# A change to a kernel

A Trainium2 kernel in raw Bass. Each change is traced through the code before it is run; then its result is given, and at the end why.

## The inputs

From the reference program:

~~~python
kernel_name = 'mk_prb_d1_jaxref_r8_66ae17'
_drawn_inputs = setup_inputs
def setup_inputs(seed: int=0):
    np.random.seed(seed)
    _w = jnp.asarray
    def _L0_attn_setup():
        import jax, jax.numpy as jnp
        import numpy as np
        HIDDEN = 256
        HEADS = 16
        HEAD_DIM = HIDDEN // HEADS
        NEG = -10000000000.0
        key = jax.random.key(seed)
        k1, k2, k3 = jax.random.split(key, 3)
        x = jax.random.normal(k1, (2, 256, HIDDEN), dtype=jnp.float32)
        w_qkv = jax.random.normal(k2, (HIDDEN, 3 * HIDDEN), dtype=jnp.float32) / np.sqrt(HIDDEN)
        w_out = jax.random.normal(k3, (HIDDEN, HIDDEN), dtype=jnp.float32) / np.sqrt(HIDDEN)
        return {'x': x, 'w_qkv': w_qkv, 'w_out': w_out}
    _L0_attn_in = _L0_attn_setup()
    def _L0_ffn_setup():
        import jax, jax.numpy as jnp
        import numpy as np
        BF16 = jnp.bfloat16
        E4M3 = jnp.float8_e4m3fn
        FEATURES = 256
        HIDDEN = 1024
        B, S = (4, 256)
        def _qdot(x, w, out_dtype=BF16):
            return jnp.dot(x.astype(E4M3), w.astype(E4M3), preferred_element_type=out_dtype)
        key = jax.random.key(seed)
        k1, k2, k3 = jax.random.split(key, 3)
        x = jax.random.normal(k1, (B, S, FEATURES), dtype=BF16)
        w_gating = jax.random.normal(k2, (2, FEATURES, HIDDEN), dtype=jnp.float32) / np.sqrt(FEATURES)
        w_linear = jax.random.normal(k3, (HIDDEN, FEATURES), dtype=jnp.float32) / np.sqrt(HIDDEN)
        return {'x': x, 'w_gating': w_gating, 'w_linear': w_linear}
    _L0_ffn_in = _L0_ffn_setup()
    _d = {'L0_attn_x': _L0_attn_in['x'], 'L0_attn_w_qkv': _L0_attn_in['w_qkv'], 'L0_attn_w_out': _L0_attn_in['w_out'], 'L0_ffn_w_gating': _L0_ffn_in['w_gating'], 'L0_ffn_w_linear': _L0_ffn_in['w_linear']}
    _x0 = _d['L0_attn_x']
    _d['L0_attn_x'] = jax.random.normal(jax.random.fold_in(jax.random.key(seed), 1), (16, 256, 256), dtype=_x0.dtype)
    del _x0
    return _d
def setup_inputs(seed=0):
    import zlib
    import numpy as np
    out = dict(_drawn_inputs(seed))
    spreads = {}
    factors = {}
    for name, (base, spread) in spreads.items():
        noise = np.random.default_rng([zlib.crc32(name.encode()), seed]).standard_normal(out[name].shape)
        drawn = base * np.exp(spread * noise) if base else spread * noise
        out[name] = jnp.asarray(drawn.astype(out[name].dtype))
    for name, factor in factors.items():
        out[name] = (out[name] * factor).astype(out[name].dtype)
    return out
~~~

## The kernel

This version passes the check below. Parts that the changes do not touch are left out, as marked.

~~~python
from contextlib import ExitStack
import concourse.bass as bass
from concourse import mybir
F32 = mybir.dt.float32
F32R = mybir.dt.float32r
BF16 = mybir.dt.bfloat16
FP8 = mybir.dt.float8e4
ALU = mybir.AluOpType
ACT = mybir.ActivationFunctionType
AXIS_X = mybir.AxisListType.X
P = 128
EPS = 1e-5
MASKED = -1e30
def attention_ffn(nc, x, w_qkv, w_out, w_gating, w_linear, out):
    B, S, D = x.shape
    H = 16
    DH = D // H
    HID = w_linear.shape[0]
    KD = D // P
    TILES = B * S // P
    CT = 4
    C = CT * P
    CHUNKS = TILES // CT
    J = HID // P
    QT = S // P
    HG = 4
    G = H // HG
    PAIRS = H // 2
    UNITS = 6
    NB = 4
    ROW = P // 2 - 1
    WARM_UP = 30
    Q_SCALE = DH ** -0.5
    QLO, QHI, KHI, KLO = range(4)
    x_tiles = x.rearrange("b (t p) d -> p (b t) d", p=P)
    out_tiles = out.rearrange("b (t p) d -> b p t d", p=P)
    xt_store = nc.dram_tensor("xt_store", (B, P, 2 * KD, S), F32, kind="Internal").ap()
    ctx = ExitStack()
    with ctx:
        def sb(name, shape, dt):
            return ctx.enter_context(nc.sbuf_tensor(name, shape, dt))
        def sem(name):
            return ctx.enter_context(nc.semaphore(name))
        xres = sb("xres", [P, TILES, D], F32)
        stack = [sb(f"stack{i}", [P, PAIRS, 2, S], F32R) for i in range(NB)]
        arena = sb("arena", [P, UNITS, 2, 512], F32)
        wg_raw = arena[:, :, :, :].rearrange("p n e b -> p (n e b)")[:, 0:2 * KD * HID].rearrange("p (g k n) -> p g k n", g=2, k=KD)
        wl_raw = arena[:, :, :, :].rearrange("p n e b -> p (n e b)")[:, 2 * KD * HID:2 * KD * HID + J * D].rearrange("p (j n) -> p j n", j=J)
        w_raw = sb("w_raw", [P, KD, 4 * D], F32)
        wq_part = sb("wq_part", [P, 2, KD, 4 * D], F32R)
        wg8 = sb("wg8", [P, 2, KD, HID], FP8)
        wl8 = sb("wl8", [P, J, D], FP8)
        xn = sb("xn", [P, CT, D], F32)
        xt_part = sb("xt_part", [P, 2, KD, C], F32R)
        x8 = sb("x8", [P, KD, C], FP8)
        gate = sb("gate", [P, 2, C], BF16)
        act8 = sb("act8", [P, J, C], FP8)
        ffn = sb("ffn", [P, 2, 2, D], BF16)
        stats = sb("stats", [P, CT, 6], F32)
        mean_var = sb("mean_var", [P, CT, 2], F32)
        var_eps = sb("var_eps", [P, CT], F32)
        rstd = sb("rstd", [P, CT], F32)
        minus_half = sb("minus_half", [P, CT], F32)
        ident = sb("ident", [P, P], F32)
        zeros = sb("zeros", [2 * DH, S], F32)
        causal = sb("causal", [P, QT, P], BF16)
        masked = sb("masked", [P, 3, 512], BF16)
        xs = [sb(f"xs{i}", [P, 2, KD, S], F32R) for i in range(2)]
        qk_part = sb("qk_part", [P, 2, 4, S], F32R)
        v_aug = [sb(f"v_aug{i}", [P, QT, H, 2 * DH], F32) for i in range(3)]
        row_max = sb("row_max", [P, 2, QT, H], F32)
        neg_max = sb("neg_max", [H, S], F32R)
        o_raw = w_raw[:, 1, :].rearrange("p (g s) -> p g s", g=G)
        y = [w_raw[:, 0, i * QT * D:(i + 1) * QT * D].rearrange("p (t d) -> p t d", t=QT) for i in range(2)]
        r_den = sb("r_den", [P, QT, H], F32)
        o_norm = xn[:, 0:QT, :]
        ot_part = xt_part[:, :, :, 0:S]
        ps = ctx.enter_context(nc.psum_tensor("ps", [P, 8, 512], F32))
        gate_ps, up_ps, xt_ps = [ps[:, i, :] for i in (0, 1)], [ps[:, i, :] for i in (2, 3)], [ps[:, i, :] for i in (4, 5)]
        max_ps, exp_ps, pv_ps, misc = ps[:, 0:3, :], ps[:, 3:5, :], ps[:, 5, :], ps[:, 6:8, :]
        down_ps = [misc[:, 0, :], misc[:, 1, :]]
        x0_in = [sem(f"x0_in{i}") for i in range(2)]
        x_in = [sem(f"x_in{i}") for i in range(3)]
        wg_in = [sem(f"wg_in{i}") for i in range(2)]
        wl_in, wq_in = sem("wl_in"), sem("wq_in")
        wg_cast = sem("wg_cast")
        wl_cast, wq_scaled, wq_hi_done, wq_split = sem("wl_cast"), sem("wq_scaled"), sem("wq_hi_done"), sem("wq_split")
        const_step, consts = sem("const_step"), sem("consts")
        stats_step, stats_done, eps_added, rstd_done, xn_done = sem("stats_step"), sem("stats_done"), sem("eps_added"), sem("rstd_done"), sem("xn_done")
        xt_ready, xt_hi, x8_done, xt_lo, xt_stored = sem("xt_ready"), sem("xt_hi"), sem("x8_done"), sem("xt_lo"), sem("xt_stored")
        gate_ready, up_ready, gelu_done, act_done = sem("gate_ready"), sem("up_ready"), sem("gelu_done"), sem("act_done")
        down_ready, ffn_done, residual_done = sem("down_ready"), sem("ffn_done"), sem("residual_done")
        xs_in = [sem(f"xs_in{i}") for i in range(2)]
        qk_ready = [sem(f"qk_ready{i}") for i in range(2)]
        qk_hi = [sem(f"qk_hi{i}") for i in range(2)]
        qk_lo = [sem(f"qk_lo{i}") for i in range(2)]
        v_ones, stack_zero, stack_ones = sem("v_ones"), sem("stack_zero"), sem("stack_ones")
        v_ready, v_done = sem("v_ready"), sem("v_done")
        stacked = [sem(f"stacked{i}") for i in range(2)]
        max_ready, max_done = sem("max_ready"), sem("max_done")
        maxt_ready, neg_done, neg_in = sem("maxt_ready"), sem("neg_done"), sem("neg_in")
        exp_ready, exp_done, p_masked = sem("exp_ready"), sem("exp_done"), sem("p_masked")
        pv_ready, o_raw_done = sem("pv_ready"), sem("o_raw_done")
        o_ready, den_done, o_norm_done = sem("o_ready"), sem("den_done"), sem("o_norm_done")
        ot_ready, ot_hi, ot_lo = sem("ot_ready"), sem("ot_hi"), sem("ot_lo")
        y_ready, y_done = sem("y_ready"), sem("y_done")
        y_stored = [sem(f"y_stored{i}") for i in range(2)]
        block = ctx.enter_context(nc.Block())
        def ffn_steps(step, project):
            for c in range(CHUNKS):
                step(c, c < CHUNKS - 1, c < CHUNKS - 2)
                if c >= CHUNKS - 3 and c < CHUNKS - 1:
                    project(c - CHUNKS + 3)
        def at(c, n):
            return isinstance(c, int) and c == n
        def by_head(w, which):
            return w.rearrange("p (g j u d) -> p g u d j", g=2, u=2, d=DH) if which < 2 else w
        def by_row(w, which):
            return w.rearrange("p (g u d j) -> p g u d j", g=2, u=2, d=DH) if which < 2 else w
        def settled(eng):
            eng.nop(nofuse=True)
        def has(b):
            return 0 <= b < B
        @block.sync
        def _(sp):
            def load_x(c, n, done):
                sp.dma_start(xres[:, c * CT:(c + n) * CT, :], x_tiles[:, c * CT:(c + n) * CT, :]).then_inc(done, 16)
            for i in range(2):
                half = slice(i * CT // 2, (i + 1) * CT // 2)
                sp.dma_start(xres[:, half, :], x_tiles[:, half, :]).then_inc(x0_in[i], 16)
            for i in range(2):
                sp.dma_start(wg_raw[:, i], w_gating[i].rearrange("(k p) n -> p k n", p=P)).then_inc(wg_in[i], 16)
            load_x(1, 1, x_in[0])
            sp.dma_start(wl_raw, w_linear.rearrange("(j p) n -> p j n", p=P)).then_inc(wl_in, 16)
            load_x(2, 1, x_in[1])
            def store_xt(c):
                sp.wait_ge(xt_lo, KD * (c + 1))
                for i in range(C // S):
                    sp.dma_start(xt_store[bass.ds(c * (C // S) + i, 1)].rearrange("b p k s -> (b p) k s"),
                                 xt_part[:, :, :, i * S:(i + 1) * S].rearrange("p a k s -> p (a k) s").bitcast(F32)
                                 ).then_inc(xt_stored, 16)
            store_xt(0)
            load_x(3, CHUNKS - 3, x_in[2])
            sp.dma_start(w_raw[:, :, 0:3 * D], w_qkv.rearrange("(k p) n -> p k n", p=P)).then_inc(wq_in, 16)
            sp.dma_start(w_raw[:, :, 3 * D:4 * D], w_out.rearrange("(k p) n -> p k n", p=P)).then_inc(wq_in, 16)
            sp.wait_ge(v_ones, 4)
            for i in range(NB):
                sp.dma_start(stack[i][3:P:4, :, :, :].rearrange("p j a s -> p (j a) s").bitcast(F32),
                             zeros[:, :].unsqueeze(1).broadcast_to([2 * DH, 2 * PAIRS, S])).then_inc(stack_zero, 16)
            store_xt(1)
            sp.wait_ge(stack_zero, 16 * NB)
            for i in range(NB):
                sp.dma_start(stack[i][ROW:P:64, :, 1, :].bitcast(F32),
                             v_aug[0][0:2, 0, 0:PAIRS, :].rearrange("p h e -> p (h e)").unsqueeze(1).broadcast_to([2, PAIRS, S])
                             ).then_inc(stack_ones, 16)
            for c in range(2, CHUNKS - 3):
                store_xt(c)
            def load_xs(b):
                if b >= 2:
                    sp.wait_ge(v_ready, b - 1)
                if b == 2:
                    sp.wait_ge(xt_stored, 16 * (B - 4))
                if b == 3:
                    sp.wait_ge(xt_stored, 16 * B)
                sp.dma_start(xs[b % 2][:, :, :, :].rearrange("p a k s -> p (a k) s").bitcast(F32),
                             xt_store[b]).then_inc(xs_in[b % 2], 16)
            def fill_stack(b, g):
                sp.wait_ge(qk_lo[g], b + 1)
                if b >= NB:
                    sp.wait_ge(exp_ready, UNITS * (b - NB) + 3 * (g + 1))
                half = slice(4 * g, 4 * g + 4)
                for slot, parts in enumerate((slice(QHI, KLO), slice(QHI, KLO + 1, 2), slice(QLO, KLO, 2))):
                    sp.dma_start(stack[b % NB][slot:P:4, half, :, :].bitcast(F32),
                                 qk_part[:, g, parts, :].bitcast(F32)).then_inc(stacked[g], 16)
            def place_max(b):
                sp.wait_ge(neg_done, b + 1)
                sp.dma_start(stack[b % NB][ROW:P:64, :, 0, :].bitcast(F32), neg_max[:, :].bitcast(F32)).then_inc(neg_in, 16)
            def store_y(b):
                sp.wait_ge(y_done, b + 1)
                sp.dma_start(out_tiles[b], y[b % 2][:, :, :]).then_inc(y_stored[b % 2], 16)
            sp.wait_ge(xt_stored, 16 * (B - 6))
            load_xs(0)
            load_xs(1)
# ... lines 184 to 187 left out
            load_xs(2)
            sp.wait_ge(stack_ones, 16 * NB)
            for g in range(2):
                fill_stack(1, g)
# ... lines 192 to 203 left out
            for i in range(2):
                sp.wait_ge(y_stored[i], 16 * (B // 2))
        @block.gpsimd
        def _(pool):
            chain = [0]
            def link(ins):
                chain[0] += 1
                ins.then_inc(const_step, 1)
                pool.wait_ge(const_step, chain[0])
            nc.gpsimd.memset(minus_half[:], -0.5)
            nc.gpsimd.memset(ident[:], 0.0)
            link(nc.gpsimd.memset(causal[:], 0.0))
            link(nc.gpsimd.affine_select(ident[:], ident[:], pattern=[[1, P]], compare_op=ALU.not_equal, fill=1.0,
                                         base=0, channel_multiplier=-1))
            nc.gpsimd.affine_select(causal[:, 1, :], causal[:, 1, :], pattern=[[-1, P]], compare_op=ALU.is_ge,
                                    fill=MASKED, base=0, channel_multiplier=1).then_inc(consts, 1)
            def find_rstd(c):
                pool.wait_ge(stats_done, c + 1)
                settled(pool)
                nc.gpsimd.tensor_scalar(var_eps[:], mean_var[:, :, 1], EPS, None, ALU.add).then_inc(eps_added, 1)
                pool.wait_ge(eps_added, c + 1)
                nc.gpsimd.tensor_tensor(rstd[:], var_eps[:], minus_half[:], ALU.pow).then_inc(rstd_done, 1)
            find_rstd(0)
            find_rstd(1)
            def step(c, has_next, has_stats):
                if has_stats:
                    find_rstd(c + 2)
                for i in range(2):
                    pool.wait_ge(ffn_done, 2 * c + i + 1)
                    t = c * CT + 2 * i
                    nc.gpsimd.tensor_tensor(xres[:, bass.ds(t, 2), :], xres[:, bass.ds(t, 2), :], ffn[:, i],
                                            ALU.add).then_inc(residual_done, 1)
                if at(c, 0):
                    pool.wait_ge(wq_in, 32)
                    nc.gpsimd.tensor_scalar(w_raw[:, :, 0:D], w_raw[:, :, 0:D], Q_SCALE, None, ALU.mult).then_inc(wq_scaled, 1)
            ffn_steps(step, lambda b: None)
            def mask(b, n):
                pool.wait_ge(exp_done, UNITS * b + n + 1)
                width = P if n % 3 == 0 else 2 * P
                diag = arena[:, n, :, :].rearrange("p e (h q) -> p (e h) q", q=width)[:, :, 0:P]
                nc.gpsimd.affine_select(diag, diag, pattern=[[0, 1024 // width], [1, P]], compare_op=ALU.is_ge, fill=0.0,
                                        base=0, channel_multiplier=-1).then_inc(p_masked, 1)
            for b in range(B):
                for n in range(UNITS):
                    mask(b, n)
        @block.vector
        def _(dve):
            def tile(c, i):
                return xres[:, bass.ds(c * CT + i, 1), :].rearrange("p a d -> p (a d)")
            def find_stats(c, i):
                if at(c, 0) and i % 2 == 0:
                    dve.wait_ge(x0_in[i // 2], 16)
                elif i == 0 and isinstance(c, int):
                    dve.wait_ge(x_in[min(c, 3) - 1], 16)
                if i == 0 and not isinstance(c, int):
                    dve.wait_ge(x_in[2], 16)
                ins = nc.vector.bn_stats(stats[:, i, :], tile(c, i))
                if i == CT - 1:
                    ins.then_inc(stats_step, 1)
            def aggregate(c):
                dve.wait_ge(stats_step, c + 1)
                settled(dve)
                for i in range(CT):
                    last = nc.vector.bn_aggr(mean_var[:, i, :], stats[:, i, :])
                last.then_inc(stats_done, 1)
            def normalize(c, i):
                if i == 0:
                    dve.wait_ge(rstd_done, c + 1)
                    if not at(c, 0):
                        dve.wait_ge(xt_ready, KD * c)
                ins = nc.vector.tensor_scalar(xn[:, i, :], tile(c, i), mean_var[:, i, 0:1], rstd[:, i:i + 1],
                                              ALU.subtract, ALU.mult)
                if i == CT - 1:
                    ins.then_inc(xn_done, 1)
            def split_xt(c):
                for k in range(KD):
                    dve.wait_ge(xt_hi, KD * c + k + 1)
                    nc.vector.tensor_tensor(xt_part[:, 1, k, :], xt_ps[k][:], xt_part[:, 0, k, :].bitcast(F32),
                                            ALU.subtract).then_inc(xt_lo, 1)
            for i in range(3):
                nc.vector.memset(v_aug[i][:, :, :, :], 1.0).then_inc(v_ones, 1)
            nc.vector.memset(zeros[:, :], 0.0).then_inc(v_ones, 1)
            for i in range(CT):
                find_stats(0, i)
            aggregate(0)
            for i in range(CT):
                normalize(0, i)
            dve.wait_ge(wg_in[1], 16)
            nc.vector.tensor_copy(wg8[:, 1], wg_raw[:, 1], saturate=False).then_inc(wg_cast, 1)
            for i in range(CT):
                find_stats(1, i)
            aggregate(1)
            split_xt(0)
            def step(c, has_next, has_stats):
                for j in range(J):
                    dve.wait_ge(gelu_done, J * c + j + 1)
                    dve.wait_ge(up_ready, J * c + j + 1)
                    settled(dve)
                    nc.vector.tensor_tensor(act8[:, j, :], up_ps[j % 2][:], gate[:, j % 2, :], ALU.mult, saturate=False).then_inc(act_done, 1)
                    if has_next and j < CT:
                        normalize(c + 1, j)
                    if has_stats and j >= CT:
                        find_stats(c + 2, j - CT)
                    if 1 <= c <= 4 and j == 6:
                        cols = slice((c - 1) * D, c * D)
                        dve.wait_ge(wq_hi_done, c)
                        for k in range(KD):
                            last = nc.vector.tensor_tensor(by_row(wq_part[:, 1, k, cols], c - 1), by_head(w_raw[:, k, cols], c - 1),
                                                           by_row(wq_part[:, 0, k, cols].bitcast(F32), c - 1), ALU.subtract)
                        last.then_inc(wq_split, 1)
                if has_next:
                    split_xt(c + 1)
                if has_stats:
                    aggregate(c + 2)
            def split_qk(b, u):
                dve.wait_ge(qk_hi[u], b + 1)
                nc.vector.tensor_tensor(qk_part[:, u, QLO:KLO + 1:3, :], misc[:, 1 - u, :].rearrange("p (a s) -> p a s", a=2),
                                        qk_part[:, u, QHI:KLO, :].bitcast(F32), ALU.subtract).then_inc(qk_lo[u], 1)
            def first_batches(b):
                for g in range(2):
                    split_qk(b, g)
            ffn_steps(step, first_batches)
            def find_max(b, n):
                dve.wait_ge(max_ready, UNITS * b + n + 1)
                heads, qt = (4, 0) if n % 3 == 0 else (2, 1)
                width = 512 // heads
                j0 = n // 3 * 4 + (n % 3 - 1) * 2 if qt else n // 3 * 4
                for u in range(2):
                    place = (2 * (UNITS * b + n) + u) % 3
                    for i in range(heads):
                        col = PAIRS * u + j0 + i
                        last = nc.vector.tensor_tensor_reduce(
                            masked[:, place, i * width:(i + 1) * width], max_ps[:, place, i * width:(i + 1) * width],
                            causal[:, 1 - qt:2, :].rearrange("p a k -> p (a k)"), 1.0, -3e38,
                            ALU.add, ALU.max, row_max[:, b % 2, qt, col:col + 1])
                    last.then_inc(max_done, 1)
            def negate_max(b):
                dve.wait_ge(maxt_ready, b + 1)
                if b >= 1:
                    dve.wait_ge(neg_in, 16 * b)
                nc.vector.tensor_scalar(neg_max[:, :], misc[0:H, 0, 0:S], -1.0, None, ALU.mult).then_inc(neg_done, 1)
            def normalize_o(b):
                o_ps = misc[:, :, :].rearrange("p t (h e) -> p t h e", h=H)
                dve.wait_ge(o_ready, b + 1)
                nc.vector.reciprocal(r_den[:], o_ps[:, :, :, DH]).then_inc(den_done, 1)
                dve.wait_ge(den_done, b + 1)
                nc.vector.tensor_tensor(o_norm[:, :, :].rearrange("p t (h d) -> p (t h) d", h=H),
                                        misc[:, :, :].rearrange("p t (h e) -> p (t h) e", h=H)[:, :, 0:DH],
                                        r_den[:, :, :].rearrange("p t h -> p (t h)").unsqueeze(2).broadcast_to([P, QT * H, DH]),
                                        ALU.mult).then_inc(o_norm_done, 1)
            def split_ot(b):
                dve.wait_ge(ot_hi, b + 1)
                nc.vector.tensor_tensor(ot_part[:, 1], misc[:, 1, :].rearrange("p (c s) -> p c s", c=KD),
                                        ot_part[:, 0].bitcast(F32), ALU.subtract).then_inc(ot_lo, 1)
            def add_y(b):
                dve.wait_ge(y_ready, b + 1)
                if b >= 2:
                    dve.wait_ge(y_stored[b % 2], 16 * (b // 2))
                nc.vector.tensor_tensor(y[b % 2][:, :, :], misc[:, 1, :].rearrange("p (t d) -> p t d", t=QT),
                                        xres[:, b * QT:(b + 1) * QT, :], ALU.add).then_inc(y_done, 1)
            for s in range(B + 4):
                if has(s - 3):
# ... lines 366 to 382 left out
                if has(s - 2):
                    normalize_o(s - 2)
                if has(s):
                    find_max(s, 4)
        @block.scalar
        def _(act):
            act.wait_ge(wg_in[0], 16)
            nc.scalar.copy(wg8[:, 0], wg_raw[:, 0], saturate=False).then_inc(wg_cast, 1)
            def evacuate_xt(c):
                for k in range(KD):
                    act.wait_ge(xt_ready, KD * c + k + 1)
                    settled(act)
                    nc.scalar.copy(x8[:, k, :], xt_ps[k][:], saturate=False).then_inc(x8_done, 1)
                    if k == 0 and not (isinstance(c, int) and c == 0):
                        act.wait_ge(xt_stored, 16 * (C // S) * c)
                    nc.scalar.copy(xt_part[:, 0, k, :], xt_ps[k][:]).then_inc(xt_hi, 1)
            evacuate_xt(0)
            def step(c, has_next, has_stats):
                for j in range(J):
                    act.wait_ge(gate_ready, J * c + j + 1)
                    if j >= 2:
                        act.wait_ge(act_done, J * c + j - 1)
                    nc.scalar.activation(gate[:, j % 2, :], gate_ps[j % 2][:], ACT.Gelu_apprx_tanh).then_inc(gelu_done, 1)
                    if at(c, 0) and j >= J // 2:
                        rows = slice(2 * j - J, 2 * j - J + 2)
                        act.wait_ge(wl_in, 16)
                        nc.scalar.copy(wl8[:, rows, :], wl_raw[:, rows, :], saturate=False).then_inc(wl_cast, 1)
                    if 1 <= c <= 4 and j == 4:
                        if c == 1:
                            act.wait_ge(wq_scaled, 1)
                        cols = slice((c - 1) * D, c * D)
                        for k in range(KD):
                            last = nc.scalar.copy(by_row(wq_part[:, 0, k, cols], c - 1), by_head(w_raw[:, k, cols], c - 1))
                        last.then_inc(wq_hi_done, 1)
                if has_next:
                    evacuate_xt(c + 1)
                for i in range(2):
                    act.wait_ge(down_ready, 2 * c + i + 1)
                    if not (isinstance(c, int) and c == 0):
                        act.wait_ge(residual_done, 2 * c + i - 1)
                    nc.scalar.copy(ffn[:, i], down_ps[i].rearrange("p (t d) -> p t d", t=2)).then_inc(ffn_done, 1)
            def evacuate_qk(b, u):
                act.wait_ge(qk_ready[u], b + 1)
                if b >= 1:
                    act.wait_ge(stacked[u], 48 * b)
                nc.scalar.copy(qk_part[:, u, QHI:KLO, :], misc[:, 1 - u, :].rearrange("p (a s) -> p a s", a=2)).then_inc(qk_hi[u], 1)
            def evacuate_v(b):
                act.wait_ge(v_ready, b + 1)
                if b < 3:
                    act.wait_ge(v_ones, 3)
                else:
                    act.wait_ge(pv_ready, 2 * (b - 2))
                nc.scalar.copy(v_aug[b % 3][:, :, :, 0:DH], misc[:, 0, :].rearrange("p (t h d) -> p t h d", t=QT, h=H)).then_inc(v_done, 1)
            def save_o(b, u):
                act.wait_ge(pv_ready, 2 * b + u + 1)
                if b >= 1:
                    act.wait_ge(o_ready, b)
                nc.scalar.copy(o_raw[:, 2 * u:2 * u + 2, :], pv_ps.rearrange("p (g s) -> p g s", g=2)).then_inc(o_raw_done, 1)
            def exponent(b, n):
                act.wait_ge(exp_ready, UNITS * b + n + 1)
                if b >= 1 and n % 3 == 0:
                    act.wait_ge(pv_ready, 2 * (b - 1) + n // 3 + 1)
                nc.scalar.activation(arena[:, n, :, :], exp_ps, ACT.Exp).then_inc(exp_done, 1)
            def round_ot(b):
                act.wait_ge(ot_ready, b + 1)
                if b == 0:
                    act.wait_ge(xt_stored, 16 * B)
                nc.scalar.copy(ot_part[:, 0], misc[:, 1, :].rearrange("p (c s) -> p c s", c=KD)).then_inc(ot_hi, 1)
            def first_batches(b):
                for g in range(2):
                    evacuate_qk(b, g)
                if b == 0:
                    evacuate_v(0)
# ... lines 456 to 476 left out
                    exponent(s - 1, 2)
        @block.tensor
        def _(pe):
            def transpose_x(c):
                pe.wait_ge(xn_done, c + 1)
                for k in range(KD):
                    if not (isinstance(c, int) and c == 0):
                        pe.wait_ge(xt_lo, KD * (c - 1) + k + 1)
                    for i in range(CT):
                        last = nc.tensor.transpose(xt_ps[k][:, i * P:(i + 1) * P], xn[:, i, k * P:(k + 1) * P], ident[:])
                    last.then_inc(xt_ready, 1)
            pe.wait_ge(consts, 1)
            for i in range(WARM_UP):
                nc.tensor.transpose(gate_ps[0][:, 0:P], ident[:], ident[:])
            transpose_x(0)
            pe.wait_ge(wg_cast, 2)
            def step(c, has_next, has_stats):
                started = not (isinstance(c, int) and c == 0)
                pe.wait_ge(x8_done, KD * (c + 1))
                for j in range(J):
                    if started or j >= 2:
                        pe.wait_ge(gelu_done, J * c + j - 1)
                        settled(pe)
                    for k in range(KD):
                        last = nc.tensor.matmul(gate_ps[j % 2][:], wg8[:, 0, k, j * P:(j + 1) * P], x8[:, k, :],
                                                start=(k == 0), stop=(k == KD - 1))
                    last.then_inc(gate_ready, 1)
                    if started or j >= 2:
                        pe.wait_ge(act_done, J * c + j - 1)
                        settled(pe)
                    for k in range(KD):
                        last = nc.tensor.matmul(up_ps[j % 2][:], wg8[:, 1, k, j * P:(j + 1) * P], x8[:, k, :],
                                                start=(k == 0), stop=(k == KD - 1))
                    last.then_inc(up_ready, 1)
                if has_next:
                    transpose_x(c + 1)
                if not started:
                    pe.wait_ge(wl_cast, J // 2)
                for i in range(2):
                    if c >= CHUNKS - 2:
                        pe.wait_ge(*((v_done, 1) if i == 0 and c == CHUNKS - 2 else (qk_lo[1 - i], c - CHUNKS + 3)))
                    elif started:
                        pe.wait_ge(ffn_done, 2 * (c - 1) + i + 1)
                        settled(pe)
                    for t in range(2):
                        for j in range(J):
                            tok = (2 * i + t) * P
                            if i == t == 0 and j in (0, J - 1):
                                pe.wait_ge(act_done, J * c + (J - 1 if j == 0 else J))
                                settled(pe)
                            last = nc.tensor.matmul(down_ps[i][:, t * D:(t + 1) * D], act8[:, j, tok:tok + P], wl8[:, j, :],
                                                    start=(j == 0), stop=(j == J - 1))
                    last.then_inc(down_ready, 1)
            TERMS = [(a, z, kt) for a, z in ((0, 0), (0, 1), (1, 0)) for kt in range(KD)]
            def project_qk(b, u):
                if u == 0:
                    pe.wait_ge(xs_in[b % 2], 16 * (b // 2 + 1))
                for s in range(2):
                    col = s * D + u * P
                    for i, (a, z, kt) in enumerate(TERMS):
                        last = nc.tensor.matmul(misc[:, 1 - u, s * S:(s + 1) * S], wq_part[:, a, kt, col:col + P],
                                                xs[b % 2][:, z, kt, :], start=(i == 0), stop=(i == len(TERMS) - 1))
                last.then_inc(qk_ready[u], 1)
            def project_v(b):
                for t in range(QT):
                    for i, (a, z, kt) in enumerate(TERMS):
                        last = nc.tensor.matmul(misc[:, 0, t * D:(t + 1) * D], xs[b % 2][:, z, kt, t * P:(t + 1) * P],
                                                wq_part[:, a, kt, 2 * D:3 * D], start=(i == 0), stop=(i == len(TERMS) - 1))
                last.then_inc(v_ready, 1)
            def first_batches(b):
                if b == 0:
                    pe.wait_ge(wq_split, 4)
                for g in range(2):
                    pe.wait_ge(ffn_done, 2 * (CHUNKS - 2 + b) - g)
                    project_qk(b, g)
                if b == 0:
                    pe.wait_ge(qk_lo[1], 1)
                    project_v(0)
# ... lines 555 to 610 left out
            def transpose_max(b):
                pe.wait_ge(max_done, 2 * UNITS * (b + 1))
                for t in range(QT):
                    last = nc.tensor.transpose(misc[0:H, 0, t * P:(t + 1) * P], row_max[:, b % 2, t, :], ident[:])
                last.then_inc(maxt_ready, 1)
            def transpose_o(b):
                pe.wait_ge(o_raw_done, 2 * (b + 1))
                for t in range(QT):
                    for g in range(G):
                        last = nc.tensor.transpose(misc[:, t, g * P:(g + 1) * P], o_raw[:, g, t * P:(t + 1) * P], ident[:])
                last.then_inc(o_ready, 1)
            def transpose_back(b):
                pe.wait_ge(o_norm_done, b + 1)
                for c in range(KD):
                    for t in range(QT):
                        last = nc.tensor.transpose(misc[:, 1, c * S + t * P:c * S + (t + 1) * P],
                                                   o_norm[:, t, c * P:(c + 1) * P], ident[:])
                last.then_inc(ot_ready, 1)
            def project_out(b):
                pe.wait_ge(ot_lo, b + 1)
                for t in range(QT):
                    for i, (a, z, c) in enumerate(TERMS):
                        last = nc.tensor.matmul(misc[:, 1, t * D:(t + 1) * D], ot_part[:, z, c, t * P:(t + 1) * P],
                                                wq_part[:, a, c, 3 * D:4 * D], start=(i == 0), stop=(i == len(TERMS) - 1))
                last.then_inc(y_ready, 1)
            pe.wait_ge(act_done, J * CHUNKS)
            for s in range(B + 4):
                if has(s - 1):
# ... lines 639 to 661 left out
                if has(s + 2):
                    pe.wait_ge(*((y_done, s - 2) if s >= 3 else (qk_lo[0], s + 2) if s >= 1 else (ffn_done, 2 * CHUNKS)))
                    project_qk(s + 2, 0)
                if has(s - 2):
# ... lines 666 to 668 left out
                if has(s + 1):
                    pe.wait_ge(*((neg_done, s) if s >= 1 else (ffn_done, 2 * CHUNKS - 1)))
                    project_v(s + 1)
                if has(s):
# ... lines 673 to 691 left out
_INS = ["L0_attn_x", "L0_attn_w_qkv", "L0_attn_w_out", "L0_ffn_w_gating", "L0_ffn_w_linear"]
_OUTS = [((16, 256, 256), "float32")]
def kernel(**inputs):
# ... lines 695 to 700 left out
    for name in _INS:
        a = _np.ascontiguousarray(inputs[name])
        arrays[f"in_{name}_dram"] = a
        args.append(nc.dram_tensor(f"in_{name}_dram", a.shape, _mybir.dt.from_np(a.dtype), kind="ExternalInput").ap())
    for i, (shape, dtype) in enumerate(_OUTS):
        dt = _mybir.dt.from_np(_np.dtype(dtype))
        args.append(nc.dram_tensor(f"out_{i}_dram", shape, dt, kind="ExternalOutput").ap())
# ... lines 708 to 712 left out
~~~

## The check

Each version is built for the chip and then run in the instruction-level simulator with its race detector on. The run must end, and the outputs must be finite and agree with the reference within bounds. A version can fail by a data race, a semaphore race, a deadlock, NaN or inf, wrong values, a read of memory that it has not written, or a refusal by the build. The simulator fills memory that was never written with NaN and refuses most reads of bytes that still belong to an earlier tile.

## Change 1, to the kernel above

~~~diff
--- before.py
+++ after.py
@@ -58,9 +58,7 @@
         ffn = sb("ffn", [P, 2, 2, D], BF16)
         stats = sb("stats", [P, CT, 6], F32)
         mean_var = sb("mean_var", [P, CT, 2], F32)
-        var_eps = sb("var_eps", [P, CT], F32)
         rstd = sb("rstd", [P, CT], F32)
-        minus_half = sb("minus_half", [P, CT], F32)
         ident = sb("ident", [P, P], F32)
         zeros = sb("zeros", [2 * DH, S], F32)
         causal = sb("causal", [P, QT, P], BF16)
@@ -80,13 +78,13 @@
         max_ps, exp_ps, pv_ps, misc = ps[:, 0:3, :], ps[:, 3:5, :], ps[:, 5, :], ps[:, 6:8, :]
         down_ps = [misc[:, 0, :], misc[:, 1, :]]
         x0_in = [sem(f"x0_in{i}") for i in range(2)]
-        x_in = [sem(f"x_in{i}") for i in range(3)]
+        x_in = [sem(f"x_in{i}") for i in range(CHUNKS - 1)]
         wg_in = [sem(f"wg_in{i}") for i in range(2)]
         wl_in, wq_in = sem("wl_in"), sem("wq_in")
-        wg_cast = sem("wg_cast")
+        wg_cast = [sem(f"wg_cast{i}") for i in range(2)]
         wl_cast, wq_scaled, wq_hi_done, wq_split = sem("wl_cast"), sem("wq_scaled"), sem("wq_hi_done"), sem("wq_split")
         const_step, consts = sem("const_step"), sem("consts")
-        stats_step, stats_done, eps_added, rstd_done, xn_done = sem("stats_step"), sem("stats_done"), sem("eps_added"), sem("rstd_done"), sem("xn_done")
+        stats_step, stats_done, rstd_done, xn_done = sem("stats_step"), sem("stats_done"), sem("rstd_done"), sem("xn_done")
         xt_ready, xt_hi, x8_done, xt_lo, xt_stored = sem("xt_ready"), sem("xt_hi"), sem("x8_done"), sem("xt_lo"), sem("xt_stored")
         gate_ready, up_ready, gelu_done, act_done = sem("gate_ready"), sem("up_ready"), sem("gelu_done"), sem("act_done")
         down_ready, ffn_done, residual_done = sem("down_ready"), sem("ffn_done"), sem("residual_done")
@@ -128,11 +126,16 @@
             for i in range(2):
                 half = slice(i * CT // 2, (i + 1) * CT // 2)
                 sp.dma_start(xres[:, half, :], x_tiles[:, half, :]).then_inc(x0_in[i], 16)
-            for i in range(2):
-                sp.dma_start(wg_raw[:, i], w_gating[i].rearrange("(k p) n -> p k n", p=P)).then_inc(wg_in[i], 16)
+            def load_wg(i):
+                half = slice(i * HID // 2, (i + 1) * HID // 2)
+                sp.dma_start(wg_raw[:, :, :, half].rearrange("p g k n -> p (g k) n"),
+                             w_gating.rearrange("g (k p) n -> p (g k) n", p=P)[:, :, half]).then_inc(wg_in[i], 16)
+            load_wg(0)
             load_x(1, 1, x_in[0])
+            load_wg(1)
             sp.dma_start(wl_raw, w_linear.rearrange("(j p) n -> p j n", p=P)).then_inc(wl_in, 16)
             load_x(2, 1, x_in[1])
+            load_x(3, 1, x_in[2])
             def store_xt(c):
                 sp.wait_ge(xt_lo, KD * (c + 1))
                 for i in range(C // S):
@@ -140,21 +143,22 @@
                                  xt_part[:, :, :, i * S:(i + 1) * S].rearrange("p a k s -> p (a k) s").bitcast(F32)
                                  ).then_inc(xt_stored, 16)
             store_xt(0)
-            load_x(3, CHUNKS - 3, x_in[2])
             sp.dma_start(w_raw[:, :, 0:3 * D], w_qkv.rearrange("(k p) n -> p k n", p=P)).then_inc(wq_in, 16)
             sp.dma_start(w_raw[:, :, 3 * D:4 * D], w_out.rearrange("(k p) n -> p k n", p=P)).then_inc(wq_in, 16)
-            sp.wait_ge(v_ones, 4)
-            for i in range(NB):
-                sp.dma_start(stack[i][3:P:4, :, :, :].rearrange("p j a s -> p (j a) s").bitcast(F32),
+            load_x(4, 1, x_in[3])
+            for c in range(1, CHUNKS - 3):
+                store_xt(c)
+                if c + 4 < CHUNKS:
+                    load_x(c + 4, 1, x_in[c + 3])
+                if c == 1:
+                    sp.wait_ge(v_ones, 4)
+                sp.dma_start(stack[c - 1][3:P:4, :, :, :].rearrange("p j a s -> p (j a) s").bitcast(F32),
                              zeros[:, :].unsqueeze(1).broadcast_to([2 * DH, 2 * PAIRS, S])).then_inc(stack_zero, 16)
-            store_xt(1)
             sp.wait_ge(stack_zero, 16 * NB)
             for i in range(NB):
                 sp.dma_start(stack[i][ROW:P:64, :, 1, :].bitcast(F32),
                              v_aug[0][0:2, 0, 0:PAIRS, :].rearrange("p h e -> p (h e)").unsqueeze(1).broadcast_to([2, PAIRS, S])
                              ).then_inc(stack_ones, 16)
-            for c in range(2, CHUNKS - 3):
-                store_xt(c)
             def load_xs(b):
                 if b >= 2:
                     sp.wait_ge(v_ready, b - 1)
@@ -210,32 +214,23 @@
                 chain[0] += 1
                 ins.then_inc(const_step, 1)
                 pool.wait_ge(const_step, chain[0])
-            nc.gpsimd.memset(minus_half[:], -0.5)
             nc.gpsimd.memset(ident[:], 0.0)
             link(nc.gpsimd.memset(causal[:], 0.0))
             link(nc.gpsimd.affine_select(ident[:], ident[:], pattern=[[1, P]], compare_op=ALU.not_equal, fill=1.0,
                                          base=0, channel_multiplier=-1))
             nc.gpsimd.affine_select(causal[:, 1, :], causal[:, 1, :], pattern=[[-1, P]], compare_op=ALU.is_ge,
                                     fill=MASKED, base=0, channel_multiplier=1).then_inc(consts, 1)
-            def find_rstd(c):
-                pool.wait_ge(stats_done, c + 1)
-                settled(pool)
-                nc.gpsimd.tensor_scalar(var_eps[:], mean_var[:, :, 1], EPS, None, ALU.add).then_inc(eps_added, 1)
-                pool.wait_ge(eps_added, c + 1)
-                nc.gpsimd.tensor_tensor(rstd[:], var_eps[:], minus_half[:], ALU.pow).then_inc(rstd_done, 1)
-            find_rstd(0)
-            find_rstd(1)
             def step(c, has_next, has_stats):
-                if has_stats:
-                    find_rstd(c + 2)
                 for i in range(2):
                     pool.wait_ge(ffn_done, 2 * c + i + 1)
                     t = c * CT + 2 * i
                     nc.gpsimd.tensor_tensor(xres[:, bass.ds(t, 2), :], xres[:, bass.ds(t, 2), :], ffn[:, i],
                                             ALU.add).then_inc(residual_done, 1)
-                if at(c, 0):
+                if at(c, 1):
                     pool.wait_ge(wq_in, 32)
                     nc.gpsimd.tensor_scalar(w_raw[:, :, 0:D], w_raw[:, :, 0:D], Q_SCALE, None, ALU.mult).then_inc(wq_scaled, 1)
+            nc.gpsimd.memset(zeros[:, :], 0.0).then_inc(v_ones, 1)
+            nc.gpsimd.memset(v_aug[2][:, :, :, :], 1.0).then_inc(v_ones, 1)
             ffn_steps(step, lambda b: None)
             def mask(b, n):
                 pool.wait_ge(exp_done, UNITS * b + n + 1)
@@ -253,10 +248,8 @@
             def find_stats(c, i):
                 if at(c, 0) and i % 2 == 0:
                     dve.wait_ge(x0_in[i // 2], 16)
-                elif i == 0 and isinstance(c, int):
-                    dve.wait_ge(x_in[min(c, 3) - 1], 16)
-                if i == 0 and not isinstance(c, int):
-                    dve.wait_ge(x_in[2], 16)
+                elif i == 0:
+                    dve.wait_ge(x_in[c - 1], 16)
                 ins = nc.vector.bn_stats(stats[:, i, :], tile(c, i))
                 if i == CT - 1:
                     ins.then_inc(stats_step, 1)
@@ -280,41 +273,48 @@
                     dve.wait_ge(xt_hi, KD * c + k + 1)
                     nc.vector.tensor_tensor(xt_part[:, 1, k, :], xt_ps[k][:], xt_part[:, 0, k, :].bitcast(F32),
                                             ALU.subtract).then_inc(xt_lo, 1)
-            for i in range(3):
+            for i in range(2):
                 nc.vector.memset(v_aug[i][:, :, :, :], 1.0).then_inc(v_ones, 1)
-            nc.vector.memset(zeros[:, :], 0.0).then_inc(v_ones, 1)
             for i in range(CT):
                 find_stats(0, i)
             aggregate(0)
             for i in range(CT):
                 normalize(0, i)
-            dve.wait_ge(wg_in[1], 16)
-            nc.vector.tensor_copy(wg8[:, 1], wg_raw[:, 1], saturate=False).then_inc(wg_cast, 1)
+            dve.wait_ge(wg_in[0], 16)
+            half = slice(0, HID // 2)
+            nc.vector.tensor_copy(wg8[:, :, :, half], wg_raw[:, :, :, half], saturate=False).then_inc(wg_cast[0], 1)
             for i in range(CT):
                 find_stats(1, i)
+            dve.wait_ge(wg_in[1], 16)
+            half = slice(HID // 2, HID)
+            nc.vector.tensor_copy(wg8[:, 1, :, half], wg_raw[:, 1, :, half], saturate=False).then_inc(wg_cast[1], 1)
             aggregate(1)
-            split_xt(0)
+            def split_wq(i):
+                cols = slice(i * D, (i + 1) * D)
+                dve.wait_ge(wq_hi_done, i + 1)
+                for k in range(KD):
+                    last = nc.vector.tensor_tensor(by_row(wq_part[:, 1, k, cols], i), by_head(w_raw[:, k, cols], i),
+                                                   by_row(wq_part[:, 0, k, cols].bitcast(F32), i), ALU.subtract)
+                last.then_inc(wq_split, 1)
             def step(c, has_next, has_stats):
                 for j in range(J):
                     dve.wait_ge(gelu_done, J * c + j + 1)
                     dve.wait_ge(up_ready, J * c + j + 1)
                     settled(dve)
                     nc.vector.tensor_tensor(act8[:, j, :], up_ps[j % 2][:], gate[:, j % 2, :], ALU.mult, saturate=False).then_inc(act_done, 1)
-                    if has_next and j < CT:
-                        normalize(c + 1, j)
-                    if has_stats and j >= CT:
-                        find_stats(c + 2, j - CT)
-                    if 1 <= c <= 4 and j == 6:
-                        cols = slice((c - 1) * D, c * D)
-                        dve.wait_ge(wq_hi_done, c)
-                        for k in range(KD):
-                            last = nc.vector.tensor_tensor(by_row(wq_part[:, 1, k, cols], c - 1), by_head(w_raw[:, k, cols], c - 1),
-                                                           by_row(wq_part[:, 0, k, cols].bitcast(F32), c - 1), ALU.subtract)
-                        last.then_inc(wq_split, 1)
+                    if c == 0 and j == 0:
+                        split_xt(0)
+                    if has_next and j % 2 == 0:
+                        normalize(c + 1, j // 2)
+                if has_stats:
+                    for i in range(CT):
+                        find_stats(c + 2, i)
                 if has_next:
                     split_xt(c + 1)
                 if has_stats:
                     aggregate(c + 2)
+                if 2 <= c <= 5:
+                    split_wq(c - 2)
             def split_qk(b, u):
                 dve.wait_ge(qk_hi[u], b + 1)
                 nc.vector.tensor_tensor(qk_part[:, u, QLO:KLO + 1:3, :], misc[:, 1 - u, :].rearrange("p (a s) -> p a s", a=2),
@@ -386,15 +386,14 @@
                     find_max(s, 4)
         @block.scalar
         def _(act):
-            act.wait_ge(wg_in[0], 16)
-            nc.scalar.copy(wg8[:, 0], wg_raw[:, 0], saturate=False).then_inc(wg_cast, 1)
             def evacuate_xt(c):
                 for k in range(KD):
                     act.wait_ge(xt_ready, KD * c + k + 1)
                     settled(act)
                     nc.scalar.copy(x8[:, k, :], xt_ps[k][:], saturate=False).then_inc(x8_done, 1)
-                    if k == 0 and not (isinstance(c, int) and c == 0):
-                        act.wait_ge(xt_stored, 16 * (C // S) * c)
+                if c >= 1:
+                    act.wait_ge(xt_stored, 16 * (C // S) * c)
+                for k in range(KD):
                     nc.scalar.copy(xt_part[:, 0, k, :], xt_ps[k][:]).then_inc(xt_hi, 1)
             evacuate_xt(0)
             def step(c, has_next, has_stats):
@@ -403,22 +402,26 @@
                     if j >= 2:
                         act.wait_ge(act_done, J * c + j - 1)
                     nc.scalar.activation(gate[:, j % 2, :], gate_ps[j % 2][:], ACT.Gelu_apprx_tanh).then_inc(gelu_done, 1)
+                    if at(c, 0) and j == 1:
+                        half = slice(HID // 2, HID)
+                        act.wait_ge(wg_in[1], 16)
+                        nc.scalar.copy(wg8[:, 0, :, half], wg_raw[:, 0, :, half], saturate=False).then_inc(wg_cast[1], 1)
                     if at(c, 0) and j >= J // 2:
                         rows = slice(2 * j - J, 2 * j - J + 2)
                         act.wait_ge(wl_in, 16)
                         nc.scalar.copy(wl8[:, rows, :], wl_raw[:, rows, :], saturate=False).then_inc(wl_cast, 1)
-                    if 1 <= c <= 4 and j == 4:
-                        if c == 1:
+                    if 2 <= c <= 5 and j == 4:
+                        if c == 2:
                             act.wait_ge(wq_scaled, 1)
-                        cols = slice((c - 1) * D, c * D)
+                        cols = slice((c - 2) * D, (c - 1) * D)
                         for k in range(KD):
-                            last = nc.scalar.copy(by_row(wq_part[:, 0, k, cols], c - 1), by_head(w_raw[:, k, cols], c - 1))
+                            last = nc.scalar.copy(by_row(wq_part[:, 0, k, cols], c - 2), by_head(w_raw[:, k, cols], c - 2))
                         last.then_inc(wq_hi_done, 1)
                 if has_next:
                     evacuate_xt(c + 1)
                 for i in range(2):
                     act.wait_ge(down_ready, 2 * c + i + 1)
-                    if not (isinstance(c, int) and c == 0):
+                    if c >= 1:
                         act.wait_ge(residual_done, 2 * c + i - 1)
                     nc.scalar.copy(ffn[:, i], down_ps[i].rearrange("p (t d) -> p t d", t=2)).then_inc(ffn_done, 1)
             def evacuate_qk(b, u):
@@ -480,7 +483,7 @@
             def transpose_x(c):
                 pe.wait_ge(xn_done, c + 1)
                 for k in range(KD):
-                    if not (isinstance(c, int) and c == 0):
+                    if c >= 1:
                         pe.wait_ge(xt_lo, KD * (c - 1) + k + 1)
                     for i in range(CT):
                         last = nc.tensor.transpose(xt_ps[k][:, i * P:(i + 1) * P], xn[:, i, k * P:(k + 1) * P], ident[:])
@@ -489,11 +492,13 @@
             for i in range(WARM_UP):
                 nc.tensor.transpose(gate_ps[0][:, 0:P], ident[:], ident[:])
             transpose_x(0)
-            pe.wait_ge(wg_cast, 2)
+            pe.wait_ge(wg_cast[0], 1)
             def step(c, has_next, has_stats):
-                started = not (isinstance(c, int) and c == 0)
+                started = c >= 1
                 pe.wait_ge(x8_done, KD * (c + 1))
                 for j in range(J):
+                    if not started and j == J // 2:
+                        pe.wait_ge(wg_cast[1], 2)
                     if started or j >= 2:
                         pe.wait_ge(gelu_done, J * c + j - 1)
                         settled(pe)
~~~

### Trace

1. Hunks in order.
 - Buffers: `var_eps` and `minus_half` are dropped. `rstd` stays.
 - Semaphores: `x_in` becomes CHUNKS - 1 entries, `wg_cast` becomes a pair, `eps_added` is dropped. `rstd_done` stays declared.
 - SP: `load_wg(i)` loads half the columns of both gating matrices. `x` is loaded chunk by chunk, and `store_xt`, `load_x` and the zero fill of `stack[c - 1]` now share a loop.
 - Pool: the memset of `minus_half`, `find_rstd` and its calls go. `wq_scaled` moves to c = 1. Memsets of `zeros` and `v_aug[2]` are added, each incrementing `v_ones`.
 - DVE, first hunk: `find_stats` waits on `x_in[c - 1]`. Second hunk: two `v_aug` memsets, casts of `wg8` by halves, `split_wq(i)`, `split_xt(0)` moved into `step(0)` at j = 0, `normalize` on even j, `find_stats` after the j loop.
 - ACT: the first `wg8` copy goes, `evacuate_xt` is split into two loops, half of `wg8[:, 0]` is cast at c = 0, j = 1, and the `wq_part` copies shift to c = 2..5.
 - PE: waits on `wg_cast[0]` and `wg_cast[1]`.

2. Constants: x is (16, 256, 256), so TILES = 32, CT = 4, CHUNKS = 8, HID = 1024, J = 8, KD = 2, C = 512, S = 256. `x_in` has 7 entries.

3. SP loads. `load_wg(0)`: `wg_raw[:, :, :, 0:512]`, g step 2048 and k step 1024, merges to (g k) of 4. The source g step is 256*1024 and the k step 128*1024, which also merges to 4. Both sides are [128, 4, 512] F32, so the shapes agree. `load_x(1, 1, x_in[0])`, then chunks 2 and 3 on `x_in[1]`, `x_in[2]`. Chunk 4 goes to `x_in[3]`. In the loop, c = 1, 2, 3 load chunks 5, 6, 7 on `x_in[4]`, `[5]`, `[6]`, and c = 4 loads none, since 8 < 8 is false. Chunks 1..7 each get one load on their own semaphore, matching `dve.wait_ge(x_in[c - 1], 16)`. The stack loop runs c = 1..4 for `stack[0]` to `stack[3]`, four fills of 16, matching `16 * NB`. These counts agree.

4. Pool's removed block. It held `pool.wait_ge(stats_done, c + 1)`, the write of `var_eps`, and `nc.gpsimd.tensor_tensor(rstd[:], var_eps[:], minus_half[:], ALU.pow).then_inc(rstd_done, 1)`. That last line was both the writer of `rstd` and the incrementer of `rstd_done`. The question is who takes over either role.

5. Reader side. `normalize` is between the two DVE hunks and is unchanged: `dve.wait_ge(rstd_done, c + 1)` at i = 0, then `tensor_scalar(... mean_var[:, i, 0:1], rstd[:, i:i + 1], ...)`. Two possible new sources are checked. First, `aggregate`: it also lies between the hunks, and ends in `last.then_inc(stats_done, 1)` only. The hunk offsets confirm that nothing hidden changed there: the first DVE hunk ends at old 262 / new 255 and the next starts at old 280 / new 273, both a shift of -7. Second, the added lines on any engine: SP adds DMAs incrementing `wg_in`, `x_in`, `stack_zero`, `xt_stored`; Pool adds increments of `v_ones`; DVE adds `wg_cast`, `wq_split`, `stats_step`, `xt_lo`; ACT adds `wg_cast[1]`; PE adds none. No added line names `rstd` or `rstd_done`, apart from the declaration.

6. Could an elided line increment it? The elided ranges are identical in the passing version. There Pool's block is printed in full with one increment per chunk, and the elided parts of SP, DVE, ACT and PE sit in the attention phase after the FFN steps. On DVE, `normalize(0, 0)` comes before any of those. ACT reaches its elided lines only after `evacuate_xt(0)`, which waits for `xt_ready`. PE increments `xt_ready` after `pe.wait_ge(xn_done, 1)`, which itself depends on `normalize(0, 3)`. SP stops in `store_xt(0)` on `xt_lo`. None of them could supply the missing increment beforehand.

7. First trip by hand. DVE does memset `v_aug[0]`, `v_aug[1]`, `find_stats(0, 0..3)` after `x0_in[0]` and `x0_in[1]` reach 16, then `stats_step` = 1 and `aggregate(0)` gives `stats_done` = 1. Nobody waits on `stats_done` now. `normalize(0, 0)` waits for `rstd_done` >= 1, whose value is 0 and stays there. PE: `consts` = 1, thirty warm-up transposes, then `transpose_x(0)` stops at `xn_done` >= 1. ACT stops at `xt_ready` >= 1. Pool does its four memsets and two `affine_select` calls, then stops at `ffn_done` >= 1. SP issues loads and stops at `xt_lo` >= 2. All five queues are blocked.

8. Anything met earlier? Before the stall, Pool writes `ident`, `causal`, `zeros` and `v_aug[2]`. `memset(ident)` and `memset(causal)` precede the linked wait on `const_step`, unchanged in form. DVE writes `v_aug[0]`, `v_aug[1]`, `stats` and `mean_var`: different buffers from Pool's. SP writes `xres` chunks 0 to 3, `wg_raw` halves and `wl_raw`. DVE reads only chunk 0, under its waits. No overlap without order appears.

9. `v_ones` now takes increments from two engines, two each. ACT's `act.wait_ge(v_ones, 3)` for b < 3 could be met by `zeros` and the two DVE memsets, or by other sets, so the count of 3 no longer says which three `v_aug` are ready. This is a real ambiguity, but it lies in `evacuate_v(0)`, behind the stalled FFN phase. SP's `wait_ge(v_ones, 4)` takes all four and is sound.

10. Build-side look: the `wg8[:, :, :, half]` copy is SBUF to SBUF on DVE, partition plus three dims, like the existing four-dim `v_aug` operands. The buffers shrink slightly, so space is not a concern. `EPS` and `stats_done` being unused is not an error in the printed code. `wg_cast[1]` gets one increment from DVE and one from ACT, and PE waits for the full 2.

11. Weighing: the missing increment of `rstd_done` stops every engine on every schedule, before the ambiguous `v_ones` wait and before the unwritten `rstd` can be read. The forecast is a deadlock at `normalize(0, 0)`. The version looks like an incomplete move of the rstd calculation, not a timing stub.

Verdict before the run: it deadlocks (chance of passing: 2 in 100).

### Result

The version deadlocked.

~~~text
DeadlockException: Deadlock detected!
simulate(): machine quiescent with 43 timeline(s) still parked — deadlock:
  core 0 I-1900: parked on SemWait { wait: SyncWait { sync_type: semaphore, id: 125, ant_name: Some("xt_ready"), wait_mode: sem_ge_imm, wait_value: Some(1), wait_reg: None }, receive_overhead_ns: 4 }
  core 0 I-2736: parked on SemWait { wait: SyncWait { sync_type: semaphore, id: 124, ant_name: Some("xn_done"), wait_mode: sem_ge_imm, wait_value: Some(1), wait_reg: None }, receive_overhead_ns: 29 }
  core 0 I-367: parked on SemWait { wait: SyncWait { sync_type: semaphore, id: 135, ant_name: Some("ffn_done"), wait_mode: sem_ge_imm, wait_value: Some(1), wait_reg: None }, receive_overhead_ns: 35 }
[cut]
~~~

## Trying a fix

Steps 4 to 7 already found this fault. ACT parked on `xt_ready` >= 1, PE on `xn_done` >= 1 and Pool on `ffn_done` >= 1 all wait behind DVE's `rstd_done` wait, presumably among the cut lines. The repair supplies `rstd` on DVE, and mends step 9's count of 3.

~~~diff
--- before.py
+++ after.py
@@ -260,4 +260,7 @@
                     last = nc.vector.bn_aggr(mean_var[:, i, :], stats[:, i, :])
                 last.then_inc(stats_done, 1)
+                dve.wait_ge(stats_done, c + 1)
+                settled(dve)
+                nc.vector.tensor_scalar(rstd[:], mean_var[:, :, 1], EPS, -0.5, ALU.add, ALU.pow).then_inc(rstd_done, 1)
             def normalize(c, i):
                 if i == 0:
@@ -433,5 +436,5 @@
                 act.wait_ge(v_ready, b + 1)
                 if b < 3:
-                    act.wait_ge(v_ones, 3)
+                    act.wait_ge(v_ones, 4)
                 else:
                     act.wait_ge(pv_ready, 2 * (b - 2))
~~~

Each of the eight `aggregate` calls now raises `rstd_done` once, before the `normalize` that waits for that count. DVE rewrites `rstd` only after the previous chunk's `normalize` calls in its own queue. The four `v_ones` increments all precede Pool's FFN steps, so a wait for 4 is met. Remaining risks are `ALU.pow` on DVE and the moved `stack_ones` reads of `v_aug[0]`, whose order before `evacuate_v(0)` now rests on the ring alone. The counts otherwise agree, so a pass is likely. Chance of passing: 82 in 100.

The patched version was refused by the build.

~~~text
DOES NOT COMPILE: (TensorScalarPtr: I-610)Source Kernel "kernel:"File "kernel.py",line 264 [INTERNAL_ERROR] [NCC_IXCG864] ISA check failed
 6# 0x000055877E29A59B in bin/walrus_driver
[cut]
~~~

### A second try, on top of the first

The run shows that the first patch fell short. The build stopped before any simulation, so the deadlock diagnosis was not tested again. The message names a TensorScalarPtr at line 264 and an ISA check failure. Counted from the hunk at new line 248, line 264 is the added `nc.vector.tensor_scalar(rstd[:], mean_var[:, :, 1], EPS, -0.5, ALU.add, ALU.pow)`. The message is cut and names no field. The likely offender is `ALU.pow` there, since the passing kernel uses it only in a Pool `tensor_tensor`, and the other DVE `tensor_scalar` calls use other operations. The repair has to supply `rstd` with a form already accepted. Pool's two instructions are that form, so the removed `find_rstd`, its operands and `eps_added` return. The lost computation is the fault; every other part of the change stays.

~~~diff
--- before.py
+++ after.py
@@ -59,5 +59,7 @@
         stats = sb("stats", [P, CT, 6], F32)
         mean_var = sb("mean_var", [P, CT, 2], F32)
+        var_eps = sb("var_eps", [P, CT], F32)
         rstd = sb("rstd", [P, CT], F32)
+        minus_half = sb("minus_half", [P, CT], F32)
         ident = sb("ident", [P, P], F32)
         zeros = sb("zeros", [2 * DH, S], F32)
@@ -85,5 +87,5 @@
         wl_cast, wq_scaled, wq_hi_done, wq_split = sem("wl_cast"), sem("wq_scaled"), sem("wq_hi_done"), sem("wq_split")
         const_step, consts = sem("const_step"), sem("consts")
-        stats_step, stats_done, rstd_done, xn_done = sem("stats_step"), sem("stats_done"), sem("rstd_done"), sem("xn_done")
+        stats_step, stats_done, eps_added, rstd_done, xn_done = sem("stats_step"), sem("stats_done"), sem("eps_added"), sem("rstd_done"), sem("xn_done")
         xt_ready, xt_hi, x8_done, xt_lo, xt_stored = sem("xt_ready"), sem("xt_hi"), sem("x8_done"), sem("xt_lo"), sem("xt_stored")
         gate_ready, up_ready, gelu_done, act_done = sem("gate_ready"), sem("up_ready"), sem("gelu_done"), sem("act_done")
@@ -215,4 +217,5 @@
                 ins.then_inc(const_step, 1)
                 pool.wait_ge(const_step, chain[0])
+            nc.gpsimd.memset(minus_half[:], -0.5)
             nc.gpsimd.memset(ident[:], 0.0)
             link(nc.gpsimd.memset(causal[:], 0.0))
@@ -221,5 +224,15 @@
             nc.gpsimd.affine_select(causal[:, 1, :], causal[:, 1, :], pattern=[[-1, P]], compare_op=ALU.is_ge,
                                     fill=MASKED, base=0, channel_multiplier=1).then_inc(consts, 1)
+            def find_rstd(c):
+                pool.wait_ge(stats_done, c + 1)
+                settled(pool)
+                nc.gpsimd.tensor_scalar(var_eps[:], mean_var[:, :, 1], EPS, None, ALU.add).then_inc(eps_added, 1)
+                pool.wait_ge(eps_added, c + 1)
+                nc.gpsimd.tensor_tensor(rstd[:], var_eps[:], minus_half[:], ALU.pow).then_inc(rstd_done, 1)
+            find_rstd(0)
+            find_rstd(1)
             def step(c, has_next, has_stats):
+                if has_stats:
+                    find_rstd(c + 2)
                 for i in range(2):
                     pool.wait_ge(ffn_done, 2 * c + i + 1)
@@ -260,7 +273,4 @@
                     last = nc.vector.bn_aggr(mean_var[:, i, :], stats[:, i, :])
                 last.then_inc(stats_done, 1)
-                dve.wait_ge(stats_done, c + 1)
-                settled(dve)
-                nc.vector.tensor_scalar(rstd[:], mean_var[:, :, 1], EPS, -0.5, ALU.add, ALU.pow).then_inc(rstd_done, 1)
             def normalize(c, i):
                 if i == 0:
~~~

The build accepted these Pool instructions in the passing version. `rstd_done` again rises once per chunk, eight in all, and `aggregate(c + 2)` depends on no residual of chunk c, so Pool's earlier wait closes no cycle. DVE overwrites `mean_var` only after a `rstd_done` wait. The main risk is hidden behind the deadlock: the order of the `stack_ones` reads against `evacuate_v(0)`, or another instruction the build never reached. That leaves a pass likely. Chance of passing: 86 in 100.

The patched version passed the check.

The pass confirms that the lost Pool calculation was the fault; the patched version was not run on a chip. The patch cures it and gives up only the removal of that calculation and its buffers. The wait for 4 on `v_ones` mends no slip: `load_xs(0)` already follows `sp.wait_ge(v_ones, 4)`. That `ALU.pow` caused the refusal was not tested alone. The word "now" in "now rests on the ring alone" is false: the kernel before the change rests on the same order. In both, SP issues the `stack_ones` reads ahead of `load_xs(0)`. On each ring the writes of that load come after those reads, and `evacuate_v(0)` runs only after the full count of `xs_in[0]`.

## Why change 1 failed

The deciding rule comes from the code: a wait for a count needs increments that add up to it, and a wait for 1 with no increment left never ends. Before the change, `find_rstd` gave `rstd_done` one increment for each chunk, after `rstd` was written, and so protected the reads in `normalize`. A chip would hang too (not run); the Trainium skill's page on debugging hangs lists unsatisfiable semaphore waits as a cause.

The trace in hindsight. The forecast was right, by the real cause. Steps 4, 5 and 7 decided it.

Step 9 is false in "This is a real ambiguity". SP issues `load_xs(0)` only after `sp.wait_ge(v_ones, 4)`. `project_v(0)` follows `project_qk(0, 0)`, which waits for `xs_in[0]`, and `evacuate_v(0)` first waits for `v_ready`. All 4 increments have landed before the wait for 3, so raising it to 4 in the patched version changes nothing that the order needs.

Step 6 is loose in placing every left-out line after the FFN steps: no call of `ffn_steps` is printed for ACT or PE, so those calls must stand in the left-out lines. Its check that the queues stall in printed lines before reaching left-out ones does not depend on that placement. The result settles the question of a hidden incrementer.

To carry over. When a change deletes a helper on one engine, list every semaphore that it incremented and every buffer that it wrote, and look for a surviving wait or read on any engine. Before calling a shared count ambiguous, follow the waits that come before it for one that already requires the full count. When the lost work is moved to another engine, check that the build accepts the instruction there.
